# A change to a kernel

A Trainium2 kernel in Tile for eight cores. Each change is traced through the code before it is run; then its result is given, and at the end why.

## The inputs

The reference program's inputs, by name, type and shape, before any split over the cores:

~~~text
x: bfloat16 [4, 56, 56, 128]
L0_conv_qkv_w: bfloat16 [384, 128]
L0_conv_qkv_b: bfloat16 [384]
L0_conv_rpb: bfloat16 [4, 13, 13]
L0_conv_proj_w: bfloat16 [128, 128]
L0_conv_proj_b: bfloat16 [128]
L1_attn_Wq: bfloat16 [128, 128]
L1_attn_bq: bfloat16 [128]
L1_attn_Wk: bfloat16 [128, 128]
L1_attn_bk: bfloat16 [128]
L1_attn_Wv: bfloat16 [128, 128]
L1_attn_bv: bfloat16 [128]
L1_ffn_sigma: bfloat16 [16]
L1_ffn_phi: bfloat16 [4096, 16]
L1_ffn_M_u: bfloat16 [4, 3, 128, 128]
L1_ffn_M_phi_plus: bfloat16 [4, 16, 128, 128]
L1_ffn_M_phi_minus: bfloat16 [4, 16, 128, 128]
L1_ffn_log_weights: bfloat16 [4]
L1_ffn_gumbel: bfloat16 [4]
~~~

## The kernel

This version passes the check below.

~~~python
import contextlib
import numpy as np
import concourse.bass as bass
import concourse.tile as tile
from concourse import mybir
from concourse.libnrt import PhysicalAddress, get_dma_mask_from_physical, logical_to_physical_core_id
from concourse.kernels.custom_comms.operand import DstId, remote_transfer
BF = mybir.dt.bfloat16
F32 = mybir.dt.float32
I32 = mybir.dt.int32
ALU = mybir.AluOpType
ACT = mybir.ActivationFunctionType
AX = mybir.AxisListType
C = 128
NH = 4
TP = 98
NT = 16
STRIP = 392
WR, WC = 34, 63
KR, KC = 13, 9
NK = KR * KC
NCH = 7
QLO = [max(0, 9 * j - 6) for j in range(NCH)]
QHI = [min(55, 9 * j + 8) for j in range(NCH)]
QN = [7 * (b - a + 1) for a, b in zip(QLO, QHI)]
NEG = -30000.0
HALF = 1568
PHN = 784
PHP = 112 + PHN
NB = 7
W_S = 912
def input_shard_spec():
    return {"x": (("core_a", "core_b"), None, None, None)}
def _np_consts():
    bf = mybir.dt.np(BF)
    pk = np.zeros((128, PK_N), np.float32)
    pk[:, O_ID:O_ID + 128] = np.eye(128)
    for st in range(4):
        pk[:NK, O_IX + st * NK:O_IX + (st + 1) * NK] = np.eye(NK)
        pk[NK + st, O_IX + st * NK:O_IX + (st + 1) * NK] = 1.0
    w, r = 8 - np.arange(NK) // KR, 12 - np.arange(NK) % KR
    for qr in range(7):
        for p in range(NK):
            i = r[p] - qr
            if 0 <= i <= 6:
                pk[13 * i + w[p], O_A + qr * NK + p] = 1.0
        for rel in range(15):
            ok = (r - qr >= 0) & (r - qr <= 6) & (w <= rel) & (rel <= w + 6)
            pk[:NK, O_MN + qr * 15 + rel] = np.where(ok, 0.0, NEG)
    for o in range(87):
        for c in range(15):
            pk[o, O_CM + c] = float(o % 13 < 9 and o % 13 <= 14 - c <= o % 13 + 6)
    for jp in range(NCH):
        pk[2 if jp == 0 else (0 if jp == 6 else 1), O_OH + jp] = 1.0
    for st in range(4):
        pk[:4, O_SL + st * 121 + NK + st] = 1.0
    fp = np.zeros((2, 128, 140), np.float32)
    for g in range(32):
        fp[:, 4 * g:4 * g + 4, 4 * g:4 * g + 4] = 1.0 / (4 * 3136)
    for h in range(4):
        fp[:, 32 * h:32 * h + 32, 128 + h] = 1.0
    fp[:, :, 132:136] = np.arange(4)
    for h in range(2):
        fp[h, :, 136] = h
        fp[h, :, 137] = 1 - h
        fp[h, :, 138] = 1 - 2 * h
    vp = np.zeros((2, 3, 3, NK), np.float32)
    for h in range(2):
        for a in range(3):
            for b in range(3):
                ok = np.ones(NK, bool)
                if a == 0 and h == 0:
                    ok &= r >= 3
                if a == 2 and h == 1:
                    ok &= r <= 9
                if b == 0:
                    ok &= w >= 3
                if b == 2:
                    ok &= w <= 4
                vp[h, b, a] = ok
    return dict(pk=pk.astype(bf), fp=fp, vp=vp.reshape(2, 3, -1).astype(bf))
O_ID, O_IX, O_SL = 0, 128, 128 + 4 * NK
O_A = O_SL + 4 * 121
O_MN = O_A + 7 * NK
O_CM = O_MN + 105
O_OH = O_CM + 15
PK_N = O_OH + 7
def kernel(tc, ins, outs):
    nc = tc.nc
    nc.scalar.preload_act_table_set("natural_log_exp_and_others")
    v, s, g, pe, sy = nc.vector, nc.scalar, nc.gpsimd, nc.tensor, nc.sync
    out = outs[0]
    K = {k: nc.inline_tensor(a, name="c_" + k) for k, a in _np_consts().items()}
    pid = sy.partition_id()
    h = pid % 2
    with contextlib.ExitStack() as es:
        P = es.enter_context(tc.tile_pool(name="per", bufs=1))
        D = es.enter_context(tc.tile_pool(name="dram", bufs=1, space=bass.MemoryType.DRAM))
        uT = P.tile([128, 2, 2, PHP], BF, name="uT")
        t2all = P.tile([TP, 16, C], BF, name="t2all")
        kvpeer = P.tile([128, C], F32, name="kvpeer")
        PIECES = ((0, 4), (4, 4), (8, 4), (12, 2), (14, 2))
        gath = [D.tile([4, n, TP, 2, C], BF, name="gath%d" % t) for t, (_, n) in enumerate(PIECES)]
        uTo = P.tile([128, 2, 2, 392], BF, name="uTo")
        t2o = P.tile([TP, 2, 8, C], BF, name="t2o")
        kvf = P.tile([128, C], F32, name="kvf")
        ident = P.tile([128, 128], BF, name="ident")
        ones = P.tile([128, 128], BF, name="ones")
        wm = P.tile([128, 16], F32, name="wm")
        WI = P.tile([128, 4, C], BF, name="WI")
        MA = P.tile([128, 16, C], BF, name="MA")
        MB = P.tile([128, 16, C], BF, name="MB")
        CM = P.tile([128, 4, C], BF, name="CM")
        idx = P.tile([128, 1], I32, name="idx")
        g.memset(uT[:, :, :, 0:112], 0.0)
        coll = es.enter_context(tc.collective(
            replica_groups=[list(range(8))],
            shared_outs=[uT[:], t2all[:], kvpeer[:]] + [x[:] for x in gath], sems=8))
        xf = ins["x"].rearrange("b h w c -> (b h w) c")
        xt = xf.rearrange("(i p two) c -> p i (two c)", p=TP, two=2)
        with contextlib.ExitStack() as s1:
            A = s1.enter_context(tc.tile_pool(name="s1", bufs=1))
            s0 = contextlib.ExitStack()
            PO = s0.enter_context(tc.tile_pool(name="pso0", bufs=2, space=bass.MemoryType.PSUM))
            PA = s0.enter_context(tc.tile_pool(name="psa0", bufs=5, space=bass.MemoryType.PSUM))
            Wk = s1.enter_context(tc.tile_pool(name="s1w", bufs=2))
            E = A
            x1 = A.tile([TP, NT, C], F32, name="x1")
            xo = A.tile([TP, NT, C], BF, name="xo")
            xp = E.tile([TP, NT, C], BF, name="xp")
            sy.dma_start(out=xo[:].rearrange("p (i two) c -> p i (two c)", two=2), in_=xt[:, bass.ds(h * 8, 8), :])
            sy.dma_start(out=xp[:].rearrange("p (i two) c -> p i (two c)", two=2), in_=xt[:, bass.ds(8 - h * 8, 8), :])
            xh = E.tile([84, 4, C], BF, name="xh")
            s.dma_start(out=ident[:], in_=K["pk"][:, 0:128])
            s.dma_start(out=xh[:], in_=xf[25 * 56:31 * 56, :].rearrange("(k p) c -> p k c", p=84))
            qw = E.tile([128, 4, C], BF, name="qw")
            s.dma_start(out=qw[:, 0:3, :], in_=ins["L0_conv_qkv_w"].rearrange("(k p) c -> p k c", p=128))
            fp = E.tile([128, 140], F32, name="fp")
            sy.dma_start(out=fp[:], in_=K["fp"][bass.ds(h, 1), :, :].rearrange("a p k -> (a p) k"))
            grp, hm, io4, cs = fp[:, 0:128], fp[:, 128:132], fp[:, 132:136], fp[:, 136:140]
            cm = E.tile([87, 4, 15], BF, name="cm")
            rp = ins["L0_conv_rpb"][:]
            g.dma_start(out=cm[:], in_=bass.AP(rp.tensor, rp.offset + 34, [[1, 87], [169, 4], [1, 15]]))
            pk = E.tile([128, PK_N - O_A], BF, name="pk")
            s.dma_start(out=pk[:], in_=K["pk"][:, O_A:])
            ixs = A.tile([128, O_A - 128], BF, name="ixs")
            identx = ixs[:, 0:4 * NK].rearrange("p (s k) -> p s k", k=NK)
            sel4 = ixs[0:4, 4 * NK:].rearrange("p (s k) -> p s k", k=NK + 4)
            s.dma_start(out=qw[:, 3, :], in_=ins["L0_conv_proj_w"][:, :])
            bqk = E.tile([128, 2], BF, name="bqk")
            s.dma_start(out=bqk[:], in_=ins["L0_conv_qkv_b"][0:256].rearrange("(k p) -> p k", p=128))
            rpf = A.tile([128, 676], BF, name="rpf")
            g.dma_start(out=rpf[:], in_=bass.AP(rp.tensor, rp.offset, [[0, 128], [1, 676]]))
            bv3 = A.tile([3, C], BF, name="bv3")
            a = ins["L0_conv_qkv_b"][:]
            g.dma_start(out=bv3[:], in_=bass.AP(a.tensor, a.offset + 256, [[0, 3], [1, C]]))
            bpb = A.tile([1, C], BF, name="bpb")
            a = ins["L0_conv_proj_b"][:]
            g.dma_start(out=bpb[:], in_=bass.AP(a.tensor, a.offset, [[0, 1], [1, C]]))
            vp = A.tile([3, 3, NK], BF, name="vp")
            sy.dma_start(out=vp[:].rearrange("c a k -> c (a k)"), in_=K["vp"][bass.ds(h, 1), :, :].rearrange("o c k -> (o c) k"))
            lw = E.tile([128, 2, 4], BF, name="lw")
            for i, nm in enumerate(("L1_ffn_log_weights", "L1_ffn_gumbel")):
                a = ins[nm][:]
                g.dma_start(out=lw[:, i, :], in_=bass.AP(a.tensor, a.offset, [[0, 128], [1, 4]]))
            sg = E.tile([64, 1], BF, name="sg")
            a = ins["L1_ffn_sigma"][:]
            g.dma_start(out=sg[:], in_=bass.AP(a.tensor, a.offset, [[0, 4], [1, 16], [1, 1]]))
            ph = E.tile([128, NB, 64], BF, name="ph")
            phi = ins["L1_ffn_phi"]
            pf = phi[0:4 * PHN, :].rearrange("(x four) k -> x (four k)", four=4)
            pm = phi[3:3 + 4 * (PHN - 1), :].rearrange("(x four) k -> x (four k)", four=4)
            o3, o1 = bass.ds(h * 16, 48), bass.ds(h * 16, 16)
            sy.dma_start(out=ph[:, 0:6, 0:48], in_=pf[0:768, o3].rearrange("(b p) k -> p b k", p=128))
            sy.dma_start(out=ph[0:16, 6, 0:48], in_=pf[768:784, o3])
            sy.dma_start(out=ph[0:1, 0, 48:64], in_=phi[0:1, :])
            sy.dma_start(out=ph[1:128, 0, 48:64], in_=pm[0:127, o1])
            sy.dma_start(out=ph[:, 1:6, 48:64], in_=pm[127:767, o1].rearrange("(b p) k -> p b k", p=128))
            sy.dma_start(out=ph[0:16, 6, 48:64], in_=pm[767:783, o1])
            abk = A.tile([128, 1], BF, name="abk")
            g.dma_start(out=abk[:], in_=ins["L1_attn_bk"].rearrange("(p o) -> p o", o=1))
            abv = A.tile([128, C], BF, name="abv")
            a = ins["L1_attn_bv"][:]
            g.dma_start(out=abv[:], in_=bass.AP(a.tensor, a.offset, [[0, 128], [1, C]]))
            aq = A.tile([128, C], BF, name="aq")
            akv = A.tile([128, 2, C], BF, name="akv")
            g.dma_start(out=aq[:], in_=ins["L1_attn_Wq"][:, :])
            g.dma_start(out=akv[:, 0, :], in_=ins["L1_attn_Wk"][:, :])
            g.dma_start(out=akv[:, 1, :], in_=ins["L1_attn_Wv"][:, :])
            abq = E.tile([128, 1], BF, name="abq")
            g.dma_start(out=abq[:], in_=ins["L1_attn_bq"].rearrange("(p o) -> p o", o=1))
            g.dma_start(out=ixs[:], in_=K["pk"][:, 128:O_A])
            abqf = A.tile([128, 1], F32, name="abqf")
            ident4 = A.tile([4, 4], F32, name="ident4")
            v.tensor_copy(ident4[:], ident[0:4, 0:4])
            vse = [A.tile([TP, 4, C + 1], BF, name="vs%d" % i) for i in range(4)]
            for t in vse:
                v.memset(t[:], 1.0)
            KTp = A.tile([128, 4, WC, KR], BF, name="KTp")
            g.memset(KTp[:, :, 0:4, :], 0.0)
            g.memset(KTp[:, :, 60:63, :], 0.0)
            Bt = A.tile([128, NCH, 4, 7, 15], BF, name="Bt")
            onef = A.tile([128, 128], F32, name="onef")
            g.memset(onef[:], 1.0)
            xT = E.tile([128, WR, WC], BF, name="xT")
            zer = A.tile([1, 512], BF, name="zer")
            v.memset(ones[:], 1.0)
            v.memset(zer[:], 0.0)
            v.memset(xT[:], 0.0)
            for st in range(4):
                ps = PA.tile([128, 2, 2, TP], BF, tag="acc")
                for i in range(2):
                    for par in range(2):
                        pe.transpose(ps[:, par, i, :], xo[:, 4 * st + 2 * i + par, :], ident[:TP, :TP])
                for par in range(2):
                    (v.tensor_copy if par else s.copy)(
                        xT[:, 3 + 7 * st:10 + 7 * st, 3 + par:59 + par:2][:, :, 0:28],
                        ps[:, par].rearrange("c i (p) -> c (i p)").rearrange("c (r q) -> c r q", q=28))
            for e in range(2):
                ps = PA.tile([128, 2, 84], BF, tag="acc")
                for i in range(2):
                    pe.transpose(ps[:, i, :], xh[:, 2 * e + i, :], ident[:84, :84])
                r0 = 0 if e == 0 else 31
                v.tensor_scalar_mul(xT[:, r0:r0 + 3, 3:59], ps[:].rearrange("c i p -> c (i p)").rearrange("c (r q) -> c r q", q=56), cs[:, e:e + 1])
            xTp = A.tile([128, 4, WC, KR], BF, name="xTp")
            for st in range(4):
                (s.copy, s.copy, g.tensor_copy, g.tensor_copy)[st](
                    xTp[:, st], xT[:, 7 * st:7 * st + KR, :][:, ::-1, ::-1].rearrange("c r w -> c w r"))
            gr = PO.tile([128, 512], F32, tag="o")
            for n, t in enumerate((xo, xp)):
                for i in range(NT):
                    pe.matmul(gr[:, 0:128], lhsT=t[:, i, :], rhs=t[:, i, :], start=(n == 0 and i == 0), stop=(n == 1 and i == NT - 1))
            gs = PO.tile([128, 512], F32, tag="o")
            for n, t in enumerate((xo, xp)):
                for i in range(NT):
                    pe.matmul(gs[:, 0:1], lhsT=t[:, i, :], rhs=ones[:TP, 0:1], start=(n == 0 and i == 0), stop=(n == 1 and i == NT - 1))
            st2 = E.tile([128, 2], F32, name="st2")
            gd = E.tile([128, 128], F32, name="gd")
            v.tensor_mul(gd[:], gr[:, 0:128], ident[:])
            v.reduce_sum(st2[:, 1:2], gd[:], axis=AX.X)
            v.tensor_copy(st2[:, 0:1], gs[:, 0:1])
            gm = PA.tile([128, 512], F32, tag="acc")
            pe.matmul(gm[:, 0:2], lhsT=grp, rhs=st2[:], start=True, stop=True)
            sgf = E.tile([64, 1], F32, name="sgf")
            sgm = E.tile([64, 2], F32, name="sgm")
            v.tensor_scalar(sgm[:, 0:1], sg[:], 0.0, None, op0=ALU.is_gt)
            v.tensor_scalar(sgm[:, 1:2], sg[:], 1e-18, None, op0=ALU.max)
            s.activation(sgf[:], sgm[:, 1:2], ACT.Ln)
            s.activation(sgf[:], sgf[:], ACT.Exp, scale=0.25)
            v.tensor_mul(sgf[:], sgf[:], sgm[:, 0:1])
            v.tensor_scalar_mul(ph[0:1, 0, 48:64], ph[0:1, 0, 48:64], cs[0:1, 0:1])
            phT = E.tile([64, W_S], BF, name="phT")
            phS = E.tile([32, W_S], BF, name="phS")
            v.memset(phT[:, 0:127], 0.0)
            v.memset(phS[:, 0:127], 0.0)
            for b0 in range(0, NB, 4):
                pA = PA.tile([64, 512], F32, tag="acc", name="pA")
                pB = PA.tile([32, 512], F32, tag="acc", name="pB")
                n = 0
                for b in range(b0, min(NB, b0 + 4)):
                    w = 128 if b < 6 else 16
                    pe.matmul(pA[:, n:n + w], lhsT=ph[:w, b, :], rhs=ident[:w, :w], start=True, stop=True)
                    pe.matmul(pB[:, n:n + w], lhsT=ph[:w, b, 0:32], rhs=ident[:w, :w], start=True, stop=False)
                    pe.matmul(pB[:, n:n + w], lhsT=ph[:w, b, 32:64], rhs=ident[:w, :w], start=False, stop=True)
                    n += w
                o = 127 + 128 * b0
                s.activation(phT[:, o:o + n], pA[:, :n], ACT.Copy, scale=sgf[:])
                s.activation(phS[:, o:o + n], pB[:, :n], ACT.Copy, scale=sgf[0:32, :])
            Sd = D.tile([96, W_S], BF, name="Sd")
            Sdr = Sd[:].rearrange("(k x) c -> x k c", x=6)
            sy.dma_start(out=Sdr[0:4, :, 0:911], in_=phT[:, 0:911])
            sy.dma_start(out=Sdr[4:6, :, 0:911], in_=phS[:, 0:911])
            sdt, sdo = Sd[:].tensor, Sd[:].offset
            def load_filters(q):
                t = P.tile([128, 2, 6, PHN], BF, tag="HG", bufs=3, name="HG%d" % q)
                sy.dma_start(out=t[:].rearrange("p k x c -> p (k x) c"), in_=bass.AP(sdt, sdo + 12 * q * W_S, [[1, 128], [W_S, 12], [1, PHN]]))
                return t
            mv = E.tile([128, 4], F32, name="mv")
            v.tensor_copy(mv[:, 0:2], gm[:, 0:2])
            v.tensor_mul(mv[:, 2:3], mv[:, 0:1], mv[:, 0:1])
            v.tensor_sub(mv[:, 2:3], mv[:, 1:2], mv[:, 2:3])
            v.tensor_scalar(mv[:, 2:3], mv[:, 2:3], 0.0, 1e-5, op0=ALU.max, op1=ALU.add)
            s.activation(mv[:, 3:4], mv[:, 2:3], ACT.Ln)
            s.activation(mv[:, 3:4], mv[:, 3:4], ACT.Exp, scale=-0.5)
            negm = E.tile([128, 3], BF, name="negm")
            v.tensor_scalar_mul(negm[:], mv[:, 0:1].to_broadcast([128, 3]), -1.0)
            SC = 32 ** -0.5
            wp = PA.tile([128, 4, 128], BF, tag="acc")
            for i in range(4):
                pe.transpose(wp[:, i, :], qw[:, i, :], ident[:])
            wqkv = A.tile([128, 3, C], BF, name="wqkv")
            v.tensor_scalar(wqkv[:, 1:3, :], wp[:, 1:3, :], mv[:, 3:4], None, op0=ALU.mult)
            v.tensor_scalar(wqkv[:, 0, :], wp[:, 0, :], mv[:, 3:4], SC, op0=ALU.mult, op1=ALU.mult)
            wpT = A.tile([128, C], BF, name="wpT")
            s.copy(wpT[:], wp[:, 3, :])
            bb = PA.tile([128, 512], F32, tag="acc")
            for i in range(2):
                pe.matmul(bb[:, i:i + 1], lhsT=wqkv[:, i, :], rhs=negm[:, 0:1], start=True, stop=True)
            bb2 = PA.tile([128, 512], F32, tag="acc")
            pe.matmul(bb2[0:3, 0:128], lhsT=negm[:], rhs=wqkv[:, 2, :], start=True, stop=True)
            bqf = E.tile([128, 2], F32, name="bqf")
            v.scalar_tensor_tensor(bqf[:, 0:1], bqk[:, 0:1], SC, bb[:, 0:1], op0=ALU.mult, op1=ALU.add)
            v.tensor_add(bqf[:, 1:2], bqk[:, 1:2], bb[:, 1:2])
            v.tensor_add(bv3[:], bb2[0:3, 0:128], bv3[:])
            vbr = A.tile([3, NCH, C], BF, name="vbr")
            g.tensor_mul(vbr[:], bv3[:].unsqueeze(1).to_broadcast([3, NCH, C]), pk[0:3, O_OH - O_A:O_OH - O_A + NCH].unsqueeze(2).to_broadcast([3, NCH, C]))
            cmm = E.tile([87, 4, 15], BF, name="cmm")
            v.tensor_mul(cmm[:], cm[:], pk[:87, O_CM - O_A:O_CM - O_A + 15].unsqueeze(1).to_broadcast([87, 4, 15]))
            ps = PA.tile([128, 7, 4, 15], F32, tag="acc")
            for qr in range(7):
                o = qr * NK
                pe.matmul(ps[:NK, qr], lhsT=pk[:87, o:o + NK], rhs=cmm[:, :, ::-1], start=True, stop=True)
            mn = pk[:NK, O_MN - O_A:O_CM - O_A].rearrange("p (r q) -> p r q", q=15)
            B0 = A.tile([NK, 4, 7, 15], BF, name="B0")
            EB = A.tile([NK, 4, 7, 15], BF, name="EB")
            v.tensor_add(B0[:].rearrange("p h r q -> p r h q"), ps[:NK], mn.unsqueeze(2).to_broadcast([NK, 7, 4, 15]))
            s.activation(EB[:], B0[:], ACT.Exp)
            room = A.tile([128, 1], F32, name="room")
            v.tensor_copy(room[:], mv[:, 0:1])
            v.reduce_max(room[:], rpf[:], axis=AX.X, apply_absolute_value=True)
            v.tensor_scalar(room[:], room[:], -1.0, 60.0, op0=ALU.mult, op1=ALU.add)
            sm = E.tile([128, 8, 4], F32, name="sm")
            v.tensor_add(sm[:, 0, :], lw[:, 0, :], lw[:, 1, :])
            v.reduce_max(sm[:, 1, 0:1], sm[:, 0, :], axis=AX.X, negate=True)
            s.activation(sm[:, 2, :], sm[:, 0, :], ACT.Exp, bias=sm[:, 1, 0:1], accum_out=sm[:, 1, 1:2])
            v.reciprocal(sm[:, 1, 2:3], sm[:, 1, 1:2])
            v.tensor_scalar_mul(sm[:, 2, :], sm[:, 2, :], sm[:, 1, 2:3])
            v.reduce_max(sm[:, 1, 3:4], sm[:, 2, :], axis=AX.X)
            v.tensor_scalar(sm[:, 3, :], sm[:, 2, :], sm[:, 1, 3:4], -100.0, op0=ALU.is_ge, op1=ALU.mult)
            v.tensor_add(sm[:, 3, :], sm[:, 3, :], io4)
            v.tensor_reduce(sm[:, 4, 0:1], sm[:, 3, :], axis=AX.X, op=ALU.min)
            v.tensor_scalar_add(sm[:, 4, 1:2], sm[:, 4, 0:1], 100.0)
            v.tensor_copy(idx[:], sm[:, 4, 1:2])
            v.tensor_scalar(sm[:, 5, :], io4, sm[:, 4, 1:2], None, op0=ALU.is_equal)
            v.tensor_sub(sm[:, 5, :], sm[:, 5, :], sm[:, 2, :])
            v.tensor_add(sm[:, 5, :], sm[:, 5, :], sm[:, 2, :])
            v.memset(wm[:], 0.0)
            for i in range(4):
                n = 16 >> i
                v.tensor_scalar(wm[:, :n], wm[:, :n], sm[:, 5, i:i + 1], None, op0=ALU.add)
            for i, t in enumerate((0, 2, 4, 8)):
                g.tensor_scalar(WI[:, i, :], ident[:], wm[:, t:t + 1], None, op0=ALU.mult)
            iv = sy.value_load(idx[0:1, 0:1], min_val=0, max_val=3)
            mu = E.tile([128, 3, C], BF, name="mu")
            sy.dma_start(out=MA[:], in_=ins["L1_ffn_M_phi_plus"][bass.ds(iv, 1)].rearrange("a k d e -> d (a k) e"))
            sy.dma_start(out=MB[:], in_=ins["L1_ffn_M_phi_minus"][bass.ds(iv, 1)].rearrange("a k d e -> d (a k) e"))
            sy.dma_start(out=mu[:], in_=ins["L1_ffn_M_u"][bass.ds(iv, 1)].rearrange("a k d e -> d (a k) e"))
            HG = [load_filters(q) for q in range(3)]
            mt = E.tile([128, 4, C], BF, name="mt")
            for q in range(4):
                ma, mb = MA[:, 4 * q:4 * q + 4, :], MB[:, 4 * q:4 * q + 4, :]
                g.tensor_scalar(mt[:], mb, cs[:, 2:3], None, op0=ALU.mult)
                g.tensor_sub(mb, ma, mt[:])
                g.tensor_add(ma, ma, mt[:])
            mh = E.tile([128, 2, 3, C], BF, name="mh")
            for i in range(2):
                g.tensor_scalar(mh[:, i], mu[:], cs[:, i:i + 1], None, op0=ALU.mult)
            g.tensor_add(CM[:, 0, :], mh[:, 1, 0, :], mh[:, 0, 1, :])
            g.tensor_copy(CM[:, 1, :], mh[:, 1, 2, :])
            g.tensor_copy(CM[:, 2, :], mh[:, 0, 0, :])
            g.tensor_add(CM[:, 3, :], mh[:, 1, 1, :], mh[:, 0, 2, :])
            s0.close()
            PB = s1.enter_context(tc.tile_pool(name="psb", bufs=2, space=bass.MemoryType.PSUM))
            PO = s1.enter_context(tc.tile_pool(name="pso", bufs=2, space=bass.MemoryType.PSUM))
            PA = s1.enter_context(tc.tile_pool(name="psa", bufs=2, space=bass.MemoryType.PSUM))
            one = lambda: PA.tile([128, 512], F32, tag="acc", name="one")
            big = lambda: PB.tile([128, 2, 512], F32, tag="big", name="big")
            xTpf = xTp[:].rearrange("c s w r -> c s (w r)")
            KTpf = KTp[:].rearrange("c s w r -> c s (w r)")
            QT = A.tile([128, 2, 28, 56], BF, name="QT")
            hm2 = A.tile([128, 2], F32, name="hm2")
            v.tensor_add(hm2[:], hm[:, 0:2], hm[:, 2:4])
            chk = A.tile([128, 8], F32, name="chk")
            kvp = A.tile([128, C + 1], F32, name="kvp")
            kmx = A.tile([128, 1], F32, name="kmx")
            def prep(st):
                bd = Wk.tile([128, 8], F32, tag="bd")
                ps = one()
                pe.matmul(ps[:, :STRIP], lhsT=wqkv[:, 0, :], rhs=xT[:, 3 + 7 * st:10 + 7 * st, 3:59], start=True, stop=True)
                qb = Wk.tile([128, STRIP], BF, tag="qb")
                s.activation(qb[:], ps[:, :STRIP], ACT.Identity, bias=bqf[:, 0:1])
                for i in range(2):
                    v.tensor_scalar(QT[:, i, 7 * st:7 * st + 7, :].rearrange("c r q -> c (r q)"), qb[:], hm2[:, i:i + 1], None, op0=ALU.mult)
                v.reduce_max(bd[:, 0:1], qb[:], axis=AX.X, apply_absolute_value=True)
                yield
                kps = big() if st < 2 else None
                for n in range(2):
                    ps = kps[:, n, :] if st < 2 else one()
                    ks = slice(52 + 364 * n, 416 + 364 * n)
                    pe.matmul(ps[:, :364], lhsT=wqkv[:, 1, :], rhs=xTpf[:, st, ks], start=True, stop=True)
                    if n:
                        v.tensor_scalar(KTpf[:, st, ks], ps[:, :364], bqf[:, 1:2], None, op0=ALU.add)
                    else:
                        s.activation(KTpf[:, st, ks], ps[:, :364], ACT.Identity, bias=bqf[:, 1:2])
                if st == 0:
                    v.tensor_scalar_mul(KTp[:, 0, :, 10:13], KTp[:, 0, :, 10:13], cs[:, 0:1])
                if st == 3:
                    v.tensor_scalar_mul(KTp[:, 3, :, 0:3], KTp[:, 3, :, 0:3], cs[:, 1:2])
                if st == 0:
                    v.reduce_max(kmx[:], KTpf[:, 0, 52:780], axis=AX.X, apply_absolute_value=True)
                else:
                    v.tensor_reduce(bd[:, 2:3], KTp[:, st, 4:60, 0:7], axis=AX.XY, op=ALU.max, apply_absolute_value=True)
                    v.tensor_tensor(kmx[:], kmx[:], bd[:, 2:3], op=ALU.max)
                v.tensor_scalar(bd[:, 4:8], hm, bd[:, 0:1], kmx[:], op0=ALU.mult, op1=ALU.mult)
                ps = one()
                pe.matmul(ps[:, 0:4], lhsT=onef[:], rhs=bd[:, 4:8], start=True, stop=True)
                v.reduce_max(bd[:, 3:4], ps[:, 0:4], axis=AX.X)
                v.tensor_tensor(chk[:, st:st + 1], bd[:, 3:4], room[:], op=ALU.is_lt)
                yield
                Vss[st] = values(st, st < 2)
            Vss = {}
            def values(st, early):
                Vs = A.tile([NK, NCH, C], BF, tag="Vs", bufs=4, name="Vs%d" % st)
                ri = (0, 1, 1, 2)[st]
                vps = big() if early else None
                for n, (j0, j1) in enumerate(((0, 4), (4, 7))):
                    vr = (vps[:NK, n, :] if early else one()[:NK]).rearrange("k (j c) -> k j c", c=C)[:, 0:j1 - j0, :]
                    pe.matmul(vr, lhsT=vp[:, ri, :], rhs=vbr[:, j0:j1, :], start=True, stop=False)
                    for jp in range(j0, j1):
                        pe.matmul(vr[:, jp - j0, :], lhsT=xTpf[:, st, jp * NK:(jp + 1) * NK], rhs=wqkv[:, 2, :], start=False, stop=(jp == j1 - 1))
                    (v.tensor_copy if n else s.copy)(Vs[:, j0:j1, :], vr)
                return Vs
            def scores(ps, off, st, j, full):
                a, b = QLO[j], QHI[j] + 1
                rel = a - (9 * j - 6)
                n = b - a
                for R in range(2):
                    dst = ps[:NK, R, off:off + 14 * n]
                    if full:
                        pe.matmul(dst, lhsT=identx[:NK + 4, st, :], rhs=Bt[:NK + 4, j, 2 * R:2 * R + 2, :, rel:rel + n], start=True, stop=False)
                    r = slice(64 * R, 64 * R + 64)
                    pe.matmul(dst, lhsT=KTpf[r, st, (6 - j) * NK:(7 - j) * NK], rhs=QT[r, :, 7 * st:7 * st + 7, a:b], start=not full, stop=True)
                return a, n, rel
            qTs = [A.tile([128, 4, TP], BF, name="qT%d" % st) for st in range(4)]
            ebk = A.tile([128, 1], F32, name="ebk")
            s.activation(ebk[:], abk[:], ACT.Exp)
            aTs = {}
            def attend(st, first):
                Vs = Vss[st]
                ot = PO.tile([128, 512], F32, tag="o")
                os_ = PO.tile([128, 512], F32, tag="o")
                otr = ot[:, :STRIP].rearrange("c (r q) -> c r q", q=56)
                osr = os_[:, :STRIP].rearrange("c (r q) -> c r q", q=56)
                for p in (ot, os_):
                    pe.matmul(p[:, :STRIP], lhsT=zer[:, 0:128], rhs=zer[:, :STRIP], start=True, stop=False, skip_group_check=True)
                for unit in ((2, 4), (0, 6), (1, 3), (5,)):
                    ps = big()
                    off, where = 0, []
                    for j in unit:
                        a, n, rel = scores(ps, off, st, j, not first)
                        where.append((j, a, n, rel, off))
                        off += 14 * n
                    PT = Wk.tile([NK, 2, 420], BF, tag="PT", bufs=3)
                    if first:
                        PE_ = Wk.tile([NK, 2, 420], BF, tag="PE", bufs=2)
                        s.activation(PE_[:, :, :off], ps[:NK, :, :off], ACT.Exp, scale=chk[:NK, st:st + 1])
                        if n == 15:
                            u = len(unit)
                            v.tensor_mul(
                                PT[:, :, :off].rearrange("k R (u f) -> k R u f", u=u), PE_[:, :, :off].rearrange("k R (u f) -> k R u f", u=u),
                                EB[:].rearrange("k (R i) r q -> k R (i r q)", R=2).unsqueeze(2).to_broadcast([NK, 2, u, 210]))
                        else:
                            for j, a, n, rel, o in where:
                                v.tensor_mul(PT[:, :, o:o + 14 * n].rearrange("k R (f q) -> k R f q", q=n), PE_[:, :, o:o + 14 * n].rearrange("k R (f q) -> k R f q", q=n),
                                             EB[:].rearrange("k (R i) r q -> k R (i r) q", R=2)[:, :, :, rel:rel + n])
                    else:
                        s.activation(PT[:, :, :off], ps[:NK, :, :off], ACT.Exp)
                    for j, a, n, rel, o in where:
                        for dst, ls in ((otr, lambda hh: Vs[:, 6 - j, 32 * hh:32 * hh + 32]), (osr, lambda hh: ones[:NK, 0:32])):
                            for hh in range(4):
                                oh = o + 7 * n * (hh % 2)
                                pe.matmul(dst[32 * hh:32 * hh + 32, :, a:a + n], lhsT=ls(hh), rhs=PT[:, hh // 2, oh:oh + 7 * n].rearrange("k (r q) -> k r q", q=n),
                                          start=False, stop=j == unit[-1] == 5, skip_group_check=True, tile_position=(0, 32 * hh))
                    yield
                lg = Wk.tile([128, STRIP], F32, tag="lg")
                s.activation(lg[:], os_[:, :STRIP], ACT.Ln)
                s.activation(lg[:], lg[:], ACT.Exp, scale=-1.0)
                aT = Wk.tile([128, 2, TP, 2], BF, tag="aT", bufs=4)
                v.tensor_mul(aT[:].rearrange("c i p two -> c (i p two)"), ot[:, :STRIP], lg[:])
                aTs[st] = aT
            def post(st, first):
                aT = aTs[st]
                late = first and st >= 2
                xs = x1[:, 4 * st:4 * st + 4, :]
                own = (lambda shape, dt: PO.tile(shape, dt, tag="o", name="own")) if late else (lambda shape, dt: PA.tile(shape, dt, tag="acc", name="own"))
                ps = own([128, 4, 128], F32)
                pe.matmul(ps[:TP], lhsT=ones[0:1, :TP], rhs=bpb[:].unsqueeze(1).to_broadcast([1, 4, C]), start=True, stop=False)
                for i in range(2):
                    for par in range(2):
                        pe.matmul(ps[:TP, 2 * i + par, :], lhsT=aT[:, i, :, par], rhs=wpT[:], start=False, stop=(i == 1 and par == 1))
                v.tensor_add(xs, xo[:, 4 * st:4 * st + 4, :], ps[:TP])
                bs = Wk.tile([TP, 4, 6], F32, tag="bs", bufs=4)
                ag = Wk.tile([TP, 4, 2], F32, tag="ag", bufs=4)
                for i in range(4):
                    v.bn_stats(bs[:, i, :], x1[:, 4 * st + i, :])
                for i in range(4):
                    v.bn_aggr(ag[:, i, :], bs[:, i, :])
                rs = Wk.tile([TP, 4], F32, tag="rs", bufs=4)
                nm = Wk.tile([TP, 4], F32, tag="nm", bufs=4)
                v.tensor_scalar(rs[:].unsqueeze(2), ag[:, :, 1:2], 1e-5, None, op0=ALU.add)
                s.activation(rs[:], rs[:], ACT.Ln)
                s.activation(rs[:], rs[:], ACT.Exp, scale=-0.5)
                v.scalar_tensor_tensor(nm[:].unsqueeze(2), ag[:, :, 0:1], -1.0, rs[:].unsqueeze(2), op0=ALU.mult, op1=ALU.mult)
                yield
                xn = Wk.tile([TP, 4, C], BF, tag="xn", bufs=4)
                for i in range(4):
                    if i % 2 and (i == 1 or st == 3):
                        s.activation(xn[:, i, :], x1[:, 4 * st + i, :], ACT.Identity, bias=nm[:, i:i + 1], scale=rs[:, i:i + 1])
                    else:
                        (g if first and i == 3 else v).tensor_scalar(xn[:, i, :], x1[:, 4 * st + i, :], ag[:, i, 0:1], rs[:, i:i + 1], op0=ALU.subtract, op1=ALU.mult)
                pt = own([128, 4, TP], BF)
                for i in range(4):
                    pe.transpose(pt[:, i, :], xn[:, i, :], ident[:TP, :TP])
                xnT = Wk.tile([128, 4, TP], BF, tag="xnT", bufs=4)
                (v.tensor_copy if late else s.copy)(xnT[:], pt[:])
                yield
                vs = vse[st]
                ks = Wk.tile([TP, 4, C], BF, tag="ks")
                if late:
                    ps = big().rearrange("p n (i k) -> p (n i) k", i=2)
                    halves = [(0, 4, ps)]
                else:
                    halves = [(i0, 2, one().rearrange("p (i k) -> p i k", i=2)) for i0 in (0, 2)]
                for i0, n, ps in halves:
                    for i in range(n):
                        pe.matmul(ps[:TP, i], lhsT=xnT[:, i0 + i, :], rhs=akv[:].rearrange("c t k -> c (t k)"), start=True, stop=True)
                    s.activation(ks[:, i0:i0 + n, :], ps[:TP, 0:n, 0:C], ACT.Exp)
                    v.tensor_copy(vs[:, i0:i0 + n, 0:C], ps[:TP, 0:n, C:2 * C])
                qps = own([128, 512], F32)
                pe.matmul(qps[:, :STRIP], lhsT=aq[:], rhs=xnT[:].rearrange("c a p -> c (a p)"), start=True, stop=True)
                s.activation(qTs[st][:].rearrange("c a p -> c (a p)"), qps[:, :STRIP], ACT.Exp, bias=abqf[:])
                yield
                if st % 2 == 0:
                    kva[0] = big()[:, 0, :] if late else one()
                ps = kva[0]
                for i in range(4):
                    pe.matmul(ps[:, 0:C + 1], lhsT=ks[:, i, :], rhs=vs[:, i, :], start=(st % 2 == 0 and i == 0), stop=(st % 2 == 1 and i == 3), skip_group_check=True)
                if st == 1:
                    v.tensor_copy(kvp[:], ps[:, 0:C + 1])
                if st == 3:
                    v.tensor_add(kvp[:], kvp[:], ps[:, 0:C + 1])
            kva = [None]
            v.tensor_copy(abqf[:], abq[:])
            def run(*gens):
                todo = list(gens)
                while todo:
                    todo = [t for t in todo if next(t, "end") != "end"]
            run(prep(0), prep(1))
            run(attend(0, True), prep(2), prep(3))
            run(attend(1, True))
            run(attend(2, True))
            run(post(0, True), post(1, True))
            run(attend(3, True))
            run(post(2, True), post(3, True))
            v.tensor_reduce(chk[:, 4:5], chk[:, 0:4], axis=AX.X, op=ALU.min)
            flag = A.tile([1, 1], I32, name="flag")
            v.tensor_copy(flag[:], chk[0:1, 4:5])
            fl = nc.values_load(flag[0:1, 0:1], engines=[mybir.EngineType.PE, mybir.EngineType.DVE, mybir.EngineType.Activation], min_val=0, max_val=1)
            with tc.If(fl == 0, preferred_fallthrough_block=False):
                v.memset(Bt[:], 0.0)
                for j in range(NCH):
                    v.tensor_copy(Bt[:NK, j], B0[:])
                for st in range(4):
                    MT = Wk.tile([4, 7, 56], BF, tag="MT", bufs=1)
                    v.memset(MT[:], -3e38)
                    for j in range(NCH):
                        ps = big()
                        a, n, rel = scores(ps, 0, st, j, True)
                        sc = Wk.tile([NK, 4, 105], BF, tag="PE", bufs=2)
                        s.copy(sc[:].rearrange("k (R i) q -> k R i q", R=2)[:, :, :, :7 * n], ps[:NK, :, :14 * n].rearrange("k R (i q) -> k R i q", i=2))
                        pt = PA.tile([105, 4, 128], BF, tag="acc")
                        for hh in range(4):
                            pe.transpose(pt[:7 * n, hh, :NK], sc[:, hh, :7 * n], ident[:NK, :NK])
                        mx = Wk.tile([105, 4], BF, tag="mx")
                        v.reduce_max(mx[:7 * n, :], pt[:7 * n, :, :NK], axis=AX.X)
                        pm = PO.tile([4, 128], BF, tag="o")
                        pe.transpose(pm[:, :7 * n], mx[:7 * n, :], ident[:7 * n, :7 * n])
                        v.tensor_tensor(MT[:, :, a:a + n], MT[:, :, a:a + n], pm[:, :7 * n].rearrange("h (r q) -> h r q", q=n), op=ALU.max)
                    v.tensor_scalar_mul(MT[:], MT[:], -1.0)
                    for j in range(NCH):
                        a, n = QLO[j], QHI[j] + 1 - QLO[j]
                        rel = a - (9 * j - 6)
                        MTm = Wk.tile([4, 4, 7, 15], BF, tag="MTm")
                        for hh in range(4):
                            v.tensor_scalar(MTm[:, hh, :, :n], MT[:, :, a:a + n], ident4[:, hh:hh + 1], None, op0=ALU.mult)
                        ps = big()[:, 0, :]
                        bsl = Bt[:NK + 4, j, :, :, rel:rel + n]
                        pe.matmul(ps[:NK + 4, :28 * n], lhsT=ident[:NK + 4, :NK + 4], rhs=bsl, start=True, stop=False)
                        pe.matmul(ps[:NK + 4, :28 * n], lhsT=sel4[:, st, :], rhs=MTm[:, :, :, :n], start=False, stop=True)
                        v.tensor_copy(bsl, ps[:NK + 4, :28 * n].rearrange("k (h r q) -> k h r q", h=4, q=n))
                for st in range(4):
                    Vss[st] = values(st, False)
                    run(attend(st, False))
                    run(post(st, False))
            kvs = A.tile([128, 1], F32, name="kvs")
            v.tensor_copy(kvs[:], kvp[:, C:C + 1])
            v.scalar_tensor_tensor(kvf[:], abv[:], kvs[:], kvp[:, 0:C], op0=ALU.mult, op1=ALU.add)
            v.tensor_scalar_mul(kvf[:], kvf[:], ebk[:])
            for arm in tc.SwitchCoreId([mybir.EngineType.Pool], n=128):
                me = arm.pa.phys
                pa = PhysicalAddress.from_phys(me ^ 1)
                coll.remote_dma_fused([remote_transfer(dst_ids=[DstId(rid=pa.rid, pnc=pa.pnc)], dma_engine_mask=0xffff,
                                                       remote_sem=coll.sems[0].sem, src=kvf[:], dst=kvpeer[:])])
            coll.wait_inc(coll.sems[0], 16, acquire=[kvpeer[:]])
            kv = A.tile([128, C], BF, name="kv")
            v.tensor_add(kv[:], kvf[:], kvpeer[:])
            bs = A.tile([TP, 16, 6], F32, name="bs2")
            ag = A.tile([TP, 16, 2], F32, name="ag2")
            rs = A.tile([TP, 16], F32, name="rs2")
            nm = A.tile([TP, 16], F32, name="nm2")
            xn2 = A.tile([TP, 16, C], BF, name="xn2")
            for st in range(4):
                ps = big()[:, 0, :].rearrange("p (i c) -> p i c", i=4)
                for i in range(4):
                    pe.matmul(ps[:TP, i, :], lhsT=qTs[st][:, i, :], rhs=kv[:], start=True, stop=True)
                xs = x1[:, 4 * st:4 * st + 4, :]
                v.tensor_add(xs, xs, ps[:TP])
                g.tensor_copy(t2o[:, :, 2 * st:2 * st + 2, :], xs.rearrange("p (i two) c -> p two i c", two=2))
                r4 = slice(4 * st, 4 * st + 4)
                for i in range(4 * st, 4 * st + 4):
                    v.bn_stats(bs[:, i, :], x1[:, i, :])
                    v.bn_aggr(ag[:, i, :], bs[:, i, :])
                v.tensor_scalar(rs[:, r4].unsqueeze(2), ag[:, r4, 1:2], 1e-5, None, op0=ALU.add)
                s.activation(rs[:, r4], rs[:, r4], ACT.Ln)
                s.activation(rs[:, r4], rs[:, r4], ACT.Exp, scale=-0.5)
                v.scalar_tensor_tensor(nm[:, r4].unsqueeze(2), ag[:, r4, 0:1], -1.0, rs[:, r4].unsqueeze(2), op0=ALU.mult, op1=ALU.mult)
                for i in range(4 * st, 4 * st + 4):
                    if i % 4 in ((0, 1, 3), (1,))[st == 3]:
                        s.activation(xn2[:, i, :], x1[:, i, :], ACT.Identity, bias=nm[:, i:i + 1], scale=rs[:, i:i + 1])
                    else:
                        (g if i % 4 == (2 if st < 3 else 0) else v).tensor_scalar(xn2[:, i, :], x1[:, i, :], ag[:, i, 0:1], rs[:, i:i + 1], op0=ALU.subtract, op1=ALU.mult)
                pt = PO.tile([128, 4, TP], BF, tag="o")
                for i in range(4):
                    pe.transpose(pt[:, i, :], xn2[:, 4 * st + i, :], ident[:TP, :TP])
                for f in range(2):
                    (v.tensor_copy if f and st == 3 else s.copy)(
                        uTo[:, :, f, 294 - 98 * st:392 - 98 * st][:, :, ::-1].rearrange("c two (i p) -> c two i p", i=2),
                        pt[:].rearrange("c (i two) (p f) -> c two i p f", two=2, f=2)[:, :, :, :, f])
        for arm in tc.SwitchCoreId([mybir.EngineType.Pool], n=128):
            me = arm.pa.phys
            hh = me & 1
            tr = []
            for k, to in enumerate((me, me ^ 1)):
                pa = PhysicalAddress.from_phys(to)
                for a in range(4):
                    tr.append(remote_transfer(dst_ids=[DstId(rid=pa.rid, pnc=pa.pnc)], dma_engine_mask=0x3 << (2 * (4 * k + a)),
                                              remote_sem=coll.sems[1].sem, src=uTo[:, a // 2, a % 2, :],
                                              dst=uT[:, a // 2, a % 2, 504 - 392 * hh:896 - 392 * hh]))
            coll.remote_dma_fused(tr)
            tr = []
            for k, to in enumerate((me, me ^ 1)):
                pa = PhysicalAddress.from_phys(to)
                tr.append(remote_transfer(dst_ids=[DstId(rid=pa.rid, pnc=pa.pnc)], dma_engine_mask=0xff << (8 * k),
                                          remote_sem=coll.sems[2].sem, src=t2o[:, to & 1].rearrange("p i c -> p (i c)"),
                                          dst=t2all[:, 8 * hh:8 * hh + 8, :].rearrange("p i c -> p (i c)")))
            coll.remote_dma_fused(tr)
        coll.wait_inc(coll.sems[1], 16, acquire=[uT[:]])
        coll.wait_inc(coll.sems[2], 16, acquire=[t2all[:]])
        with tc.tile_pool(name="zz", bufs=2) as Z, tc.tile_pool(name="fin", bufs=2) as Fp, \
                tc.tile_pool(name="psy", bufs=1, space=bass.MemoryType.PSUM) as PY, \
                tc.tile_pool(name="psz", bufs=2, space=bass.MemoryType.PSUM) as PZ:
            acc = [[PY.tile([128, 512], F32, name="y%d%d" % (p, c)) for c in range(2)] for p in range(3)]
            def uslice(par, f, a, b):
                return uT[:, par, f, PHP - b:PHP - a][:, ::-1]
            for c in range(2):
                c0 = STRIP * c
                lo = 1 if c == 0 else 0
                now = lambda f: [(0, 0, f, 0, 0), (2, 1, f, 0, 0)]
                for p, terms in ((0, now(0) + [(1, 0, 1, lo, 1), (3, 1, 1, lo, 1)]),
                                 (2, now(0) + now(1) + [(1, 0, 1, lo, 1), (3, 1, 1, lo, 1), (1, 0, 0, 0, 0), (3, 1, 0, 0, 0)])):
                    for n, (m, par, f, l, d) in enumerate(terms):
                        pe.matmul(acc[p][c][:, l:STRIP], lhsT=CM[:, m, :], rhs=uslice(par, f, c0 + l - d, c0 + STRIP - d), start=(n == 0), stop=False, skip_group_check=True)
            IDX = ((0, 2, 4), (3, 1, 5))
            po = Fp.tile([128, 1 + PHN], F32, name="po", bufs=1)
            v.memset(po[:, 0:1], 0.0)
            fos = []
            def project(q):
                zt = Z.tile([128, 2, NB, 3, 256], BF, tag="zt", name="zt%d" % q)
                def steps():
                    for par, M in ((0, MA), (1, MB)):
                        for b in range(NB):
                            ps = PZ.tile([128, 2, 256], F32, tag="z", name="z")
                            for f in range(2):
                                pe.matmul(ps[:, f, :], lhsT=uT[:, par, f, PHP - 128 * b - 128:PHP - 128 * b],
                                          rhs=M[:, 2 * q:2 * q + 2, :].rearrange("d k e -> d (k e)"), start=True, stop=True)
                            odd = q == 0 and b % 2
                            (v.tensor_copy if odd else s.copy)(zt[:, par, b, 0:2, :], ps[:])
                            (g if odd else v).tensor_add(zt[:, par, b, 2, :], zt[:, par, b, 0, :], zt[:, par, b, 1, :])
                            yield
                return zt, steps()
            zt, st_ = project(0)
            for _ in st_:
                pass
            for q in range(8):
                H = HG[q]
                def conv(p, a0, a1, kk, par, b):
                    c = a0 // STRIP
                    lo = max(a0, 128 * b)
                    last = q == 7 and kk == 1 and par == 1 and b == (a1 - 1) // 128
                    pe.matmul(acc[p][c][:, lo - STRIP * c:a1 - STRIP * c], lhsT=zt[:, par, b, p, 128 * kk:128 * kk + 128],
                              rhs=H[:, kk, IDX[par][p], lo - 128 * b:a1 - 128 * b],
                              start=(p == 1 and q == 0 and kk == 0 and par == 0 and b == 0), stop=last, skip_group_check=True)
                if q < 7:
                    zn, st_ = project(q + 1)
                    for par in range(2):
                        for kk in range(2):
                            for b in range(NB):
                                for p in range(3):
                                    for c in range(128 * b // STRIP, 2):
                                        conv(p, STRIP * c, STRIP * c + STRIP, kk, par, b)
                                if b in (0, 1, 3):
                                    next(st_, None)
                            next(st_, None)
                    for _ in st_:
                        pass
                    zt = zn
                    if q + 3 < 8:
                        HG.append(load_filters(q + 3))
                    continue
                def run(p, a0, a1):
                    for par in range(2):
                        for kk in range(2):
                            for b in range((a1 - 1) // 128 + 1):
                                conv(p, a0, a1, kk, par, b)
                piece = 0
                for a0, a1 in ((0, 392), (392, 588), (588, 784)):
                    c, n, o = a0 // STRIP, a1 - a0, a0 % STRIP
                    run(1, a0, a1)
                    s.copy(po[:, 1 + a0:1 + a1], acc[1][c][:, o:o + n])
                    run(0, a0, a1)
                    yb = Fp.tile([128, STRIP, 2], BF, tag="yb", name="yb")
                    dd = Fp.tile([128, STRIP], F32, tag="dd", name="dd")
                    v.tensor_add(dd[:, :n], acc[0][c][:, o:o + n], po[:, 1 + a0:1 + a1])
                    v.tensor_add(yb[:, :n, 0], acc[0][c][:, o:o + n], po[:, a0:a1])
                    if a0 == 0:
                        run(2, a0, a1)
                    while piece < len(PIECES) and 49 * PIECES[piece][0] < a1:
                        i0, nt = PIECES[piece]
                        b0, b1 = 49 * i0, 49 * (i0 + nt)
                        if a0:
                            run(2, b0, b1)
                        v.tensor_sub(yb[:, b0 - a0:b1 - a0, 1], acc[2][c][:, b0 % STRIP:b0 % STRIP + b1 - b0], dd[:, b0 - a0:b1 - a0])
                        ps = PZ.tile([TP, 4, C], F32, tag="z", name="ps")
                        fo = P.tile([TP, nt, C], BF, name="fo%d" % piece)
                        pe.matmul(ps[:, :nt], lhsT=ident[:TP, :TP], rhs=t2all[:, i0:i0 + nt, :], start=True, stop=False)
                        for i in range(nt):
                            x0 = b0 - a0 + 49 * i
                            pe.matmul(ps[:, i, :], lhsT=yb[:, x0:x0 + 49, :].rearrange("e p f -> e (p f)"), rhs=WI[:, (i0 + i > 1) + (i0 + i > 3) + (i0 + i > 7), :], start=False, stop=(i == nt - 1))
                        hn = nt // 2
                        s.copy(fo[:, :hn], ps[:, :hn])
                        v.tensor_copy(fo[:, hn:], ps[:, hn:nt])
                        fos.append(fo)
                        piece += 1
        of = out.rearrange("b h w c -> (b h w) c").rearrange("(b n) c -> b (n c)", b=4)
        for arm in tc.SwitchCoreId([mybir.EngineType.Pool, mybir.EngineType.SP, mybir.EngineType.Activation], n=256):
            me = arm.pa.phys
            base = arm.logical - arm.logical % 8
            r = arm.logical % 8
            to = logical_to_physical_core_id(base, arm.node_id_4 & 1, trn_type="TRN2")
            mask = get_dma_mask_from_physical(me, to)
            pa = PhysicalAddress.from_phys(to)
            for t in range(len(PIECES)):
                coll.remote_dma_fused([remote_transfer(
                    dst_ids=[DstId(rid=pa.rid, pnc=pa.pnc)], dma_engine_mask=mask, remote_sem=coll.sems[3 + t].sem,
                    src=fos[t][:].rearrange("p i c -> p i c"), dst=gath[t][r // 2, :, :, r % 2, :].rearrange("i p c -> p i c"))])
            if r == 0:
                for t, (i0, nt) in enumerate(PIECES):
                    coll.wait_inc(coll.sems[3 + t], 96, acquire=[gath[t][:]])
                    (sy if t % 2 else s).dma_start(out=of[:, i0 * 196 * C:(i0 + nt) * 196 * C], in_=gath[t][:].rearrange("b i p two c -> b (i p two c)"))
~~~

## The check

Each version is built for the chip and then run in the instruction-level simulator with its race detector on. The run must end, and the outputs must be finite and agree with the reference within bounds. A version can fail by a data race, a semaphore race, a deadlock, NaN or inf, wrong values, a read of memory that it has not written, or a refusal by the build. The simulator fills memory that was never written with NaN and refuses most reads of bytes that still belong to an earlier tile. Tile gives a tile its slot at its first write; tiles of one tag take their slots in the order in which the code first writes them, while other ready work may be reordered; a deadlock over slots is found when the kernel is built.

## Change 1, to the kernel above

~~~diff
--- before.py
+++ after.py
@@ -515,8 +515,8 @@
                 (v.tensor_copy if late else s.copy)(xnT[:], pt[:])
                 yield
                 vs = vse[st]
-                ks = Wk.tile([TP, 4, C], BF, tag="ks")
-                if late:
+                ks = Wk.tile([TP, 4, C], BF, tag="ks", bufs=4)
+                if first:
                     ps = big().rearrange("p n (i k) -> p (n i) k", i=2)
                     halves = [(0, 4, ps)]
                 else:
@@ -530,14 +530,14 @@
                 pe.matmul(qps[:, :STRIP], lhsT=aq[:], rhs=xnT[:].rearrange("c a p -> c (a p)"), start=True, stop=True)
                 s.activation(qTs[st][:].rearrange("c a p -> c (a p)"), qps[:, :STRIP], ACT.Exp, bias=abqf[:])
                 yield
-                if st % 2 == 0:
-                    kva[0] = big()[:, 0, :] if late else one()
+                if st == 0 or not first:
+                    kva[0] = big()[:, 0, :]
                 ps = kva[0]
                 for i in range(4):
-                    pe.matmul(ps[:, 0:C + 1], lhsT=ks[:, i, :], rhs=vs[:, i, :], start=(st % 2 == 0 and i == 0), stop=(st % 2 == 1 and i == 3), skip_group_check=True)
-                if st == 1:
+                    pe.matmul(ps[:, 0:C + 1], lhsT=ks[:, i, :], rhs=vs[:, i, :], start=(i == 0 and (st == 0 or not first)), stop=(i == 3 and (st == 3 or not first)), skip_group_check=True)
+                if st == 3 if first else st == 0:
                     v.tensor_copy(kvp[:], ps[:, 0:C + 1])
-                if st == 3:
+                elif not first:
                     v.tensor_add(kvp[:], kvp[:], ps[:, 0:C + 1])
             kva = [None]
             v.tensor_copy(abqf[:], abq[:])
@@ -549,9 +549,8 @@
             run(attend(0, True), prep(2), prep(3))
             run(attend(1, True))
             run(attend(2, True))
-            run(post(0, True), post(1, True))
             run(attend(3, True))
-            run(post(2, True), post(3, True))
+            run(*[post(st, True) for st in range(4)])
             v.tensor_reduce(chk[:, 4:5], chk[:, 0:4], axis=AX.X, op=ALU.min)
             flag = A.tile([1, 1], I32, name="flag")
             v.tensor_copy(flag[:], chk[0:1, 4:5])
@@ -752,7 +751,7 @@
                         fos.append(fo)
                         piece += 1
         of = out.rearrange("b h w c -> (b h w) c").rearrange("(b n) c -> b (n c)", b=4)
-        for arm in tc.SwitchCoreId([mybir.EngineType.Pool, mybir.EngineType.SP, mybir.EngineType.Activation], n=256):
+        for arm in tc.SwitchCoreId([mybir.EngineType.Pool, mybir.EngineType.SP], n=256):
             me = arm.pa.phys
             base = arm.logical - arm.logical % 8
             r = arm.logical % 8
@@ -766,4 +765,4 @@
             if r == 0:
                 for t, (i0, nt) in enumerate(PIECES):
                     coll.wait_inc(coll.sems[3 + t], 96, acquire=[gath[t][:]])
-                    (sy if t % 2 else s).dma_start(out=of[:, i0 * 196 * C:(i0 + nt) * 196 * C], in_=gath[t][:].rearrange("b i p two c -> b (i p two c)"))
+                    sy.dma_start(out=of[:, i0 * 196 * C:(i0 + nt) * 196 * C], in_=gath[t][:].rearrange("b i p two c -> b (i p two c)"))
~~~

### Trace

1. The diff, in order.
   - `ks` goes from the pool default of 2 slots to `bufs=4` in `Wk`. The KV projection takes `big()` whenever `first`.
   - `kva[0]` is `big()[:, 0, :]`, taken at st 0 on the first pass and per strip in the fallback. The start, stop and `kvp` conditions change.
   - All four `post` generators run together after `attend(3, True)`.
   - The last `SwitchCoreId` loses Activation, and all output DMAs go on `sy`.

2. Generator order. `run` advances each generator to its next yield in turn, so stage 3 writes `ks` for strips 0, 1, 2 and 3 before stage 4 reads strip 0's. Four live `ks` tiles need four slots, and `bufs=4` gives them. `xn`, `xnT`, `bs`, `ag`, `rs` and `nm` also have 4. `vs` and `qTs` are separate tiles per strip.

3. `aT`. Does moving the posts past `attend(3)` exhaust it? Four attends write four `aT` tiles, and the tag has `bufs=4`. The fifth, in the fallback, follows `post(0, True)`. `lg` is consumed inside its own attend. No cycle arises here.

4. PSUM slots. `PB` is 2 slots of 2 banks, `PO` 2 banks and `PA` 2 banks: 8 in all. Stage 1 puts strips 0 and 1 in `acc` and strips 2 and 3 in `o`. `v.tensor_add(xs, ...)` releases each. Stage 2 takes one `pt` per strip, released by the `xnT` copy. Stage 3 takes four `big` tiles in turn: strip 2 waits for strip 0's Exp and copy, which need nothing later. Each `qps` is released by its Exp. `o` follows attend 3's `ot` and `os_`, whose readers precede it. Stage 4 takes one `big`, holds it through strip 3, and no `big` is requested in between. No deadlock follows.

5. Projection layout. `big()` rearranged with `i=2` becomes [128, 4, 256]. Each matmul writes 256 fp32 = 1 KiB, two per bank. Each has `start=True, stop=True`, so clearing bits over the bank harms no open sum. ScalarE and VectorE both read these banks; Tile orders same-bank accesses of two engines.

6. KV sum, first pass. Start is true only at st 0, i 0. Strip 0's later matmuls and all of strips 1 to 3 accumulate into columns 0 to 128 of one bank. Stop is true at st 3, i 3. The Trainium skill's PSUM page says that `first_mm` clears bits over the whole bank and that later matmuls add where bits are set. No other group writes this tile's bank while it is held. All 16 terms are summed, and `if st == 3 if first else st == 0` copies them once at st 3. For st 0 to 2 the `elif not first` is false.

7. KV sum, fallback. Each strip takes a fresh tile, starts at i 0 and stops at i 3. Strip 0 copies over `kvp`, and strips 1 to 3 add. This replaces the first-pass value completely, so nothing is counted twice. `kva[0]` is never read stale.

8. Output. The SP and Pool arms remain, and the only `dma_start` issuer inside is `sy`. Each DMA still follows `wait_inc(coll.sems[3 + t], 96, acquire=[gath[t][:]])`. The five destinations are disjoint column ranges. No Activation instruction is left in the arm. How `wait_inc` picks its engine is not printed.

9. Space. `ks` is 4·128·2 = 1024 B, so the growth is 2048 B. Is there room? Bytes per partition, rounded up to 32, for `P`: `uT` 7168, `t2all` 4096, `kvpeer` and `kvf` 1024, `uTo` 3136, `t2o` 4096, `ident` and `ones` 512, `wm` 64, `WI` and `CM` 2048, `MA` and `MB` 8192, `idx` 32, three `HG` of 18816 = 56448, the five `fo` 4096. Sum 90912.

10. `A` (with `E = A`), grouped.
    - `x1`, `xo`, `xp`: 16384. `xh`, `qw`, `fp`, `cm`: 2752. `pk`, `ixs`: 3840. `bqk`, `rpf`, `bv3`, `bpb`, `vp`, `lw`, `sg`, `ph`: 3584. `abk`, `abv`, `aq`, `akv`, `abq`, `abqf`, `ident4`: 1152. Running sum 27712.
    - `vse` 4224, `KTp` 6560, `Bt` 5888, `onef` 512, `xT` 4288, `zer` 1024, `xTp` 6560. Running sum 56768.
    - `st2`, `gd`, `sgf`, `sgm` 608; `phT`, `phS` 3648; `mv`, `negm`, `wqkv`, `wpT`, `bqf`, `vbr`, `cmm` 3040; `B0`, `EB` 1728; `room`, `sm` 160; `mu`, `mt`, `mh` 3328. Running sum 69280.
    - `QT` 6272; `hm2`, `chk`, `kvp`, `kmx` 640; `Vs` 7168; `qTs` 3200; `ebk`, `flag`, `kvs` 96; `kv` 256; `bs2`, `ag2`, `rs2`, `nm2` 640; `xn2` 4096. Sum 91648.

11. `Wk` after the change: `bd` 64, `qb` 1600, `PT` 5088, `PE` 3392, `lg` 3136, `aT` 3200, `bs` 384, `ag`, `rs`, `nm` 384, `xn` 4096, `xnT` 3200, `ks` 4096, `MT` 800, `mx` 64, `MTm` 1728. Sum 31232.

12. Total: 90912 + 91648 + 31232 = 213792 B. The Trainium skill's SBUF page gives 224 KiB less 16 KiB of DMA scratch, about 208 KiB = 212992 B. The result is 800 B over. Before the change it was 211744 B, 1248 B under, which agrees with the passing state. The sum assumes that `P` reserves its `fo` tiles while `s1` is open. If those 4096 B are placed only after `s1` closes, the peak is 209696 B and fits. That placement rule is not printed.

13. Weighing. Dataflow, PSUM flags and slot order all close. The riskiest new access is the sixteen-matmul sum in one `big` bank, closed by the single `start` at st 0, i 0. The one open fault is space: the added 2048 B exceeds the 1248 B counted as free, and it would be met first, at the build. The forecast is a refusal for lack of SBUF, with real doubt over how the pool reserves `fo` and over the exact limit.

Verdict before the run: the build refuses it (chance of passing: 42 in 100).

### Result

The version was refused by the build.

~~~text
ValueError: Not enough space for pool "s1w" with 30.5 kb per partition, max_allocated=0 in MemoryType.SB. There was 29.5625 kb per partition left
Pool allocated at kernel.py:149
~~~

## Trying a fix

Step 12 found it. The message's 30.5 kb for "s1w" is step 11's 31232 B; 29.5625 kb left is 30272 B, so 960 B are missing. Four `ks` stay; `xn` dies within its own stage, so one of its four 1024 B slots can go.

~~~diff
--- before.py
+++ after.py
@@ -503,5 +503,5 @@
                 v.scalar_tensor_tensor(nm[:].unsqueeze(2), ag[:, :, 0:1], -1.0, rs[:].unsqueeze(2), op0=ALU.mult, op1=ALU.mult)
                 yield
-                xn = Wk.tile([TP, 4, C], BF, tag="xn", bufs=4)
+                xn = Wk.tile([TP, 4, C], BF, tag="xn", bufs=3)
                 for i in range(4):
                     if i % 2 and (i == 1 or st == 3):
~~~

The pool falls to 30208 B, 64 B below the 30272 B left. Strip 3's `xn` now waits for strip 0's transposes, which stand earlier and need only an `acc` slot that stage 1 has released, so no cycle forms. `xnT`, `aT` and `ks` keep four slots. The remaining risk is a fault in the new KV sum or output arm that the refusal hid; the trace of both holds, which makes a pass likely. Chance of passing: 88 in 100.

The patched version passed the check.

The run confirms that one `xn` slot fewer makes the pools fit and that the check passes; the patched version was not run on a chip. The patch cures the fault for the check. It gives up some overlap: strip 3's `xn` waits for the last use of strip 0's. The four posts and four `ks` slots stay. Taking `PT` from three slots to two would free 1696 B, but was not tried; nor was a version with fewer than four `ks` slots, so no run shows that four are needed.

## Why change 1 failed

All pools open together must fit in one partition. The rule comes from the build's message, and the Trainium skill's SBUF page, 224 KiB less 16 KiB of scratch, agrees with it to within 160 B. Before the change `Wk` needed 29184 B and fitted with 1088 B to spare; that margin, smaller than the 2048 B added, is what protected the passing kernel.

On a chip. The build refuses this version, so no program exists and nothing reaches a chip.

The trace in hindsight. Steps 9 to 12 decided it. Step 12 is false in "800 B over" (the message gives 960) and in "1248 B under" (1088 by the message's figures). Step 13 repeats the error in "the 1248 B counted as free". The listed tiles recount to the same sums, so the printed lines leave 160 B unexplained: either something else is allocated or the limit is that much lower.

The open doubt over `fo` is settled: without its 4096 B the space left would have been 34368 B, so `P` reserves it while `s1` is open. The dataflow, PSUM and output steps are borne out only as far as the patched version, which keeps all those lines except for one `xn` slot, passed.

To carry over. When a change raises `bufs` on a tag in a nearly full SBUF, add up every pool open at that moment in padded bytes, including tiles of an outer pool first written much later, and allow for a few hundred bytes that such a count can miss: here it missed 160.
